# A change to a kernel

A Trainium2 kernel in raw Bass. Each change is traced through the code before it is run; then its result is given, and at the end why.

## The inputs

The reference program's inputs, by name, type and shape:

~~~text
x: float32 [16, 512, 128]
adj: float32 [512, 512]
L0_gnn_Wg0: float32 [128, 128]
L0_gnn_bg0: float32 [128]
L0_gnn_Wg1: float32 [128, 128]
L0_gnn_bg1: float32 [128]
L0_gnn_Wih: float32 [4, 512, 128]
L0_gnn_Whh: float32 [4, 512, 128]
L0_gnn_bih: float32 [4, 512]
L0_gnn_bhh: float32 [4, 512]
L1_gnn_alpha_train: float32 [512]
L1_gnn_w: float32 [128, 128]
L1_gnn_d: float32 [128]
L1_gnn_fc_in_w: float32 [128, 128]
L1_gnn_fc_in_b: float32 [128]
L2_gnn_W1: float32 [128, 128]
L2_gnn_b1: float32 [128]
L2_gnn_W2: float32 [128, 128]
L2_gnn_b2: float32 [128]
L3_gnn_W_lin: float32 [128, 128]
L3_gnn_W_val: float32 [128, 128]
L3_gnn_a: float32 [4, 32]
L3_gnn_W_out: float32 [128, 128]
L3_gnn_src: int32 [256]
L3_gnn_dst: int32 [256]
~~~

## The kernel

This version passes the check below. Parts that the changes do not touch are left out, as marked.

~~~python
from contextlib import ExitStack
import concourse.bass as bass
import numpy as np
from concourse import mybir
F32 = mybir.dt.float32
I32 = mybir.dt.int32
ALU = mybir.AluOpType
ACT = mybir.ActivationFunctionType
AX = mybir.AxisListType
ds = bass.ds
P = 128
N = 512
C = N // P
B = 16
D = 128
TINY = 1e-30
HOUSE = N - 2
class Link:
    def __init__(self, eng, sem, lag=0):
        self.eng, self.sem, self.lag, self.n = eng, sem, lag, 0
    def __call__(self, ins):
        self.n += 1
        ins.then_inc(self.sem, 1)
        if self.n > self.lag:
            self.eng.wait_ge(self.sem, self.n - self.lag)
    def start(self, ins):
        self.n += 1
        ins.then_inc(self.sem, 1)
    def wait(self, back=0):
        self.eng.wait_ge(self.sem, self.n - back)
    def flush(self):
        self.eng.wait_ge(self.sem, self.n)
    def now(self, ins):
        self.n += 1
        ins.then_inc(self.sem, 1)
        self.flush()
    def restart(self):
        self.eng.sem_clear(self.sem)
        self.n = 0
def magnitude(dve, out, x):
    return dve.scalar_tensor_tensor(out=out, in0=x, scalar=-1.0, in1=x, op0=ALU.mult, op1=ALU.max)
def take(eng, sem, n=1):
    eng.wait_ge(sem, n)
    eng.sem_inc(sem, -n)
def allocators(nc, ctx):
    def sb(name, shape, dt=F32):
        return ctx.enter_context(nc.sbuf_tensor(name, shape, dt))
    def ps(name, shape, dt=F32):
        return ctx.enter_context(nc.psum_tensor(name, shape, dt))
    def sem(name):
        return ctx.enter_context(nc.semaphore(name))
    return sb, ps, sem
def laplacian(nc, k, adj):
    with ExitStack() as ctx:
        sb, ps, sem = allocators(nc, ctx)
        sums = sb("sums", [P, 8, C])
        dsel = sb("dsel", [P, C, P])
        dinv_row = ps("dinv_row", [P, N])
        turned = ps("turned", [P, 2, N])
# ... lines 60 to 64 left out
        root_ready = sem("root_ready")
        diag_ready = sem("diag_ready")
        row_ready = sem("row_ready")
        dve_link = sem("lap_dve_link")
# ... lines 69 to 74 left out
        def _(pool):
            link = Link(pool, pool_link)
            link(pool.memset(k.ones[:], 1.0))
            pool.affine_select(out=k.ident[:], in_=k.ones[:], compare_op=ALU.is_equal, fill=0.0, base=0,
                               pattern=[[-1, P]], channel_multiplier=1).then_inc(consts, 1)
            pool.iota(k.iota[:], pattern=[[1, N]], base=0, channel_multiplier=0,
                      allow_small_or_imprecise_dtypes=True).then_inc(consts, 1)
            pool.iota(k.node[:], pattern=[[P, C]], base=0, channel_multiplier=1,
                      allow_small_or_imprecise_dtypes=True).then_inc(consts, 1)
        @block.tensor
        def _(pe):
# ... lines 86 to 95 left out
            for c in range(C):
                last = pe.matmul(dinv_row[:, c * P:(c + 1) * P], k.ones[:], dsel[:, c, :], start=True, stop=True)
            last.then_inc(row_ready, 1)
        @block.scalar
        def _(act):
            act.wait_ge(deg_ready, 1)
            act.activation(sums[:, 5, :], sums[:, 4, :], ACT.Sqrt).then_inc(root_ready, 1)
        @block.vector
        def _(dve):
            link = Link(dve, dve_link)
            rows, cols, diag, good, deg, root, inv, tmp = (sums[:, i, :] for i in range(8))
            dve.wait_ge(adj_loaded, 16)
            dve.wait_ge(consts, 3)
            link(dve.tensor_reduce(rows, k.adj[:], AX.X, ALU.add))
            for c in range(C):
                link(dve.tensor_tensor(dsel[:, c, :], k.adj[:, c, c * P:(c + 1) * P], k.ident[:], ALU.mult))
            link(dve.tensor_reduce(diag, dsel[:], AX.X, ALU.add))
# ... lines 113 to 116 left out
            link(dve.tensor_reduce(cols, k.adj_t[:], AX.X, ALU.add))
            link(dve.tensor_tensor(deg, rows, cols, ALU.add))
            link(dve.tensor_tensor(deg, deg, diag, ALU.subtract))
            link(dve.tensor_scalar(good, deg, 0.0, None, ALU.is_gt))
            link(dve.tensor_tensor(deg, deg, good, ALU.mult))
            link(dve.tensor_tensor(deg, deg, good, ALU.subtract))
            dve.tensor_scalar(deg, deg, 1.0, None, ALU.add).then_inc(deg_ready, 1)
            dve.wait_ge(root_ready, 1)
            link(dve.reciprocal(inv, root))
            link(dve.tensor_tensor(inv, inv, deg, ALU.mult))
            link(dve.tensor_tensor(root, root, inv, ALU.add))
            link(dve.tensor_scalar(root, root, 0.5, None, ALU.mult))
            link(dve.reciprocal(inv, root))
# ... lines 130 to 135 left out
            dve.wait_ge(row_ready, 1)
# ... lines 137 to 143 left out
NB = 32
def tridiagonal(nc, k):
    with ExitStack() as ctx:
        sb, ps, sem = allocators(nc, ctx)
        BF16 = mybir.dt.bfloat16
        PARTS = 3
        A = sb("A", [P, C, N])
# ... lines 151 to 158 left out
        xx_sum = sb("xx_sum", [P, 2])
# ... lines 160 to 163 left out
        prod = sb("prod_vw", [P, C, 2 * NB])
        corr = sb("corr", [P, C])
        prod2 = sb("prod2_vw", [P, C, 2 * NB])
        corr2 = sb("corr2", [P, C])
        ae = sb("ae", [P, C])
        ax = sb("ax", [P, C])
        side = sb("side", [P, C])
        te = sb("te", [P, C])
        masks = sb("masks", [P, 2, C])
        v_low = sb("v_low", [P, C])
# ... lines 174 to 176 left out
        root = sb("root", [P, 1])
        tiny = sb("tiny", [P, 1])
        sc = sb("sc", [P, 12])
        vw_t = sb("vw_t", [2 * NB, N])
        wv_t = sb("wv_t", [2 * NB, N])
        change = ps("change", [P, C, N])
        row_e = ps("row_e", [P, 2 * NB])
        coef = ps("coef", [P, 2 * NB])
        product = ps("product", [P, C, PARTS])
        totals = ps("totals", [P, 4])
        square, alpha, s, pv = (totals[:, i:i + 1] for i in range(4))
# ... lines 188 to 190 left out
        row_ready = sem("row_ready2")
        x_ready = sem("x_ready")
        coef_ready = sem("coef_ready")
        xx_ready = sem("xx_ready")
        sums_ready = sem("sums_ready")
        root_ready = sem("root_ready2")
        parts_ready = sem("parts_ready")
        product_ready = sem("product_ready")
        tau_ready = sem("tau_ready")
# ... lines 200 to 205 left out
        dve_link = sem("tri_dve_link")
# ... lines 207 to 209 left out
        sgn, q, nb, half, tau, tau2, hk, nv1, g = (sc[:, i:i + 1] for i in range(9))
        def panels(eng, panel):
            for c0 in range(C):
                whole = P // NB - (c0 == C - 1)
                with eng.Fori(0, whole) as i:
                    panel(c0, i * NB + c0 * P, NB)
            panel(C - 1, N - NB, HOUSE - (N - NB))
        def flat(ap):
            return ap.rearrange("p c o -> p (c o)")
        @block.gpsimd
        def _(pool):
            link = Link(pool, pool_link)
# ... lines 222 to 226 left out
            for t, value in ((k.refl, 0.0), (k.tau, 0.0), (k.off, 0.0), (tiny, TINY)):
                pool.memset(t[:], value).then_inc(set_up, 1)
        @block.tensor
        def _(pe):
            def panel(c0, base, steps):
                o = c0 * P
                take(pe, panel_clear)
                near = range(c0, min(c0 + 2, C))
                with pe.Fori(0, steps) as _:
                    take(pe, grown, 2)
                    take(pe, x_ready)
# ... lines 238 to 246 stand in the diff
                    last.then_inc(row_ready, 1)
                    take(pe, parts_ready)
                    for r in range(c0, C):
                        for c in range(c0, C):
                            for i in range(PARTS):
                                last = pe.matmul(product[:, r, :], parts[:, i, c, r * P:(r + 1) * P], x_parts[:, c, :],
                                                 start=(c == c0 and i == 0), stop=(c == C - 1 and i == PARTS - 1))
                    last.then_inc(product_ready, 1)
                    take(pe, pp_ready)
                    pe.matmul(totals[:, 2:4], k.ones[:], pp_sum[:], start=True, stop=True).then_inc(dot_ready, 1)
# ... lines 257 to 267 left out
            for c in range(C):
                pe.matmul(change[:, 0, c * P:(c + 1) * P], k.ones[:], first[:, c, 0:P], start=True, stop=True)
            pe.matmul(change[:, 1, 0:P], k.ones[:], first[:, 0, P:2 * P], start=True, stop=True).then_inc(set_up, 1)
        @block.scalar
        def _(act):
            link = Link(act, act_link)
            act.wait_ge(set_up, 5)
            def panel(c0, base, steps):
                v = xezv[:, 3, c0:C]
                with act.Fori(0, steps) as j:
                    row = base + j
                    take(act, sums_ready)
                    act.activation(root[:], square, ACT.Sqrt, bias=tiny[:]).then_inc(root_ready, 1)
                    take(act, tau_ready)
                    link(act.copy(wv[:, c0:C, ds(j + NB, 1)], v.unsqueeze(2)))
                    link(act.copy(vw[:, c0:C, ds(j, 1)], v.unsqueeze(2)))
                    link(act.activation(k.off[:, ds(row, 1)], nb, ACT.Copy, scale=-1.0))
                    link(act.copy(k.tau[:, ds(row, 1)], tau))
                    link(act.copy(k.refl[:, c0:C, ds(row, 1)], v.unsqueeze(2)))
                    act.nop().then_inc(v_spread, 1)
                    link.restart()
# ... lines 289 to 292 left out
        def _(dve):
            link = Link(dve, dve_link)
            dve.wait_ge(set_up, 5)
            link(dve.tensor_scalar(A[:], k.neg[:], -1.0, None, ALU.mult))
            link(dve.memset(xezv[:], 0.0))
            link.restart()
            def panel(c0, base, steps):
# ... lines 300 to 302 left out
                low, lower = (masks[:, i, c0:C] for i in range(2))
                live = vw[:, c0:C, :]
                a, a_rest = A[:, c0:C, o:N], rest[:, c0:C, o:N]
                a_parts = [parts[:, i, c0:C, o:N] for i in range(PARTS)]
                def wide(ap):
                    return ap.unsqueeze(1).broadcast_to([P, n, 2 * NB])
                link.start(dve.memset(vw[:], 0.0))
                link.start(dve.memset(wv[:], 0.0))
                link.start(dve.tensor_copy(e, flat(first[:, c0:C, ds(base, 1)])))
                link.start(dve.tensor_tensor(x, flat(A[:, c0:C, ds(base, 1)]), flat(below[:, c0:C, ds(base, 1)]), ALU.mult))
                link(dve.tensor_copy(a_parts[0], a))
                dve.nop().then_inc(grown, 2)
                dve.nop().then_inc(x_ready, 1)
                link(dve.tensor_tensor(a_rest, a, a_parts[0], ALU.subtract))
                link(dve.tensor_copy(a_parts[1], a_rest))
                link(dve.tensor_tensor(a_parts[2], a_rest, a_parts[1], ALU.subtract))
                dve.nop().then_inc(panel_clear, 1)
                link.restart()
                def step(j):
                    row = base + j
                    link.start(dve.tensor_tensor(xx[:, :, c0:C], xezv[:, 0:2, c0:C],
                                                 xezv[:, 0:1, c0:C].broadcast_to([P, 2, n]), ALU.mult))
                    link.start(dve.tensor_copy(x_parts[:, c0:C, 0], x))
                    link.wait(1)
                    dve.tensor_reduce(xx_sum[:], xx[:, :, c0:C], AX.X, ALU.add).then_inc(xx_ready, 1)
                    link.wait()
                    link(dve.tensor_tensor(x_rest[:, c0:C], x, x_parts[:, c0:C, 0], ALU.subtract))
                    link.start(dve.tensor_copy(x_parts[:, c0:C, 1], x_rest[:, c0:C]))
                    link.start(dve.tensor_copy(low, flat(below[:, c0:C, ds(row, 1)])))
# ... lines 332 to 372 stand in the diff
                    link(dve.tensor_tensor(p[:, c0:C], ax[:, c0:C], side[:, c0:C], ALU.add))
                    link(dve.tensor_tensor(pp[:, :, c0:C], xezv[:, 2:4, c0:C],
                                           p[:, c0:C].unsqueeze(1).broadcast_to([P, 2, n]), ALU.mult))
                    dve.tensor_reduce(pp_sum[:], pp[:, :, c0:C], AX.X, ALU.add).then_inc(pp_ready, 1)
                    link.start(dve.scalar_tensor_tensor(out=side[:, c0:C], in0=p[:, c0:C], scalar=tau, in1=lower,
                                                        op0=ALU.mult, op1=ALU.mult))
                    link.start(dve.scalar_tensor_tensor(out=tp[:, c0:C], in0=p[:, c0:C], scalar=tau, in1=low,
                                                        op0=ALU.mult, op1=ALU.mult))
                    link.wait(1)
                    link.start(dve.scalar_tensor_tensor(out=base_x[:, c0:C], in0=side[:, c0:C], scalar=nv1, in1=ae[:, c0:C],
                                                        op0=ALU.mult, op1=ALU.add))
                    link(dve.tensor_copy(e, flat(first[:, c0:C, ds(row + 1, 1)])))
                    take(dve, v_spread)
                    take(dve, dot_ready)
                    link.start(dve.tensor_tensor(hk, pv, tau2, ALU.mult))
                    link.start(dve.scalar_tensor_tensor(out=x, in0=v_low[:, c0:C], scalar=s, in1=base_x[:, c0:C],
                                                        op0=ALU.mult, op1=ALU.add))
                    link.wait(1)
                    for t, col in ((wv, j), (vw, j + NB)):
                        dve.scalar_tensor_tensor(out=flat(t[:, c0:C, ds(col, 1)]), in0=v, scalar=hk,
# ... lines 393 to 401 stand in the diff
                dve.tensor_copy(vw_t[:, o:N], change[0:2 * NB, 0, o:N]).then_inc(sides_ready, 1)
                take(dve, change_ready)
                link(dve.tensor_tensor(a, a, change[:, c0:C, o:N], ALU.subtract))
                link.restart()
            panels(dve, panel)
            for c in range(C):
                link(dve.tensor_tensor(first[:, c, 0:P], A[:, c, c * P:(c + 1) * P], k.ident[:], ALU.mult))
            link(dve.tensor_scalar(first[:, 0, P:2 * P], k.ident[:], A[:, C - 1, N - 2:N - 1], None, ALU.mult))
            dve.nop().then_inc(set_up, 1)
# ... lines 411 to 417 stand in the diff
def eigenvalues(nc, k):
    L = C * CUTS
    H = N // 2
    BF16 = mybir.dt.bfloat16
    EXPONENT, TOP = 0x7F800000, 0x7F000000
    with ExitStack() as ctx:
        sb, ps, sem = allocators(nc, ctx)
        rows = sb("rows2", [P, 2, H])
        off2 = sb("off2", [P, 2, H])
        span = sb("span", [P, N])
        bound = sb("bound", [P, 1])
        width = sb("width", [P, 1])
        steps = sb("steps", [P, CUTS])
        cut = sb("cut", [P, C, CUTS])
        term = sb("term", [P, 2, L])
        size2 = sb("size2", [P, 2, 2, L], I32)
        size = sb("size", [P, 2, L], I32)
        poly = sb("poly", [P, 2, 2, BLOCK + 2, L])
        prod = sb("prod", [P, 2, 2, BLOCK, L])
        sign = sb("signs", [P, 2, 2, BLOCK, L], BF16)
        identb = sb("identb", [P, P], BF16)
# ... lines 439 to 448 stand in the diff
        prod_free = sem("prod_free")
        sign_full = sem("sign_full")
# ... lines 451 to 456 stand in the diff
        flat = cut[:].rearrange("p g j -> p (g j)")
# ... lines 458 to 464 stand in the diff
                    pool.tensor_tensor(prod[:, b], poly[:, b, :, 1:BLOCK + 1, :], poly[:, b, :, 2:BLOCK + 2, :],
                                       ALU.mult).then_inc(prod_full, 1)
                    pool.drain().then_inc(poly_free, 1)
# ... lines 468 to 474 stand in the diff
                    act.activation(sign[:, b], prod[:, b], ACT.Sign).then_inc(sign_full, 1)
                    act.drain().then_inc(prod_free, 1)
        @block.tensor
# ... lines 478 to 484 stand in the diff
                    for b in range(2):
                        take(pe, sign_full)
                        for way in range(2):
                            last = pe.matmul(total[:], identb[:], sign[:, b, way].rearrange("p s l -> p (s l)"),
# ... lines 489 to 494 stand in the diff
            dve.memset(zero[:], 0.0).then_inc(set_up, 1)
            dve.tensor_copy(identb[:], k.ident[:]).then_inc(set_up, 1)
            link(dve.tensor_copy(rows[:, 0, :], k.diag[:, 0:H]))
            link(dve.tensor_copy(rows[:, 1, :], k.diag[:, H:N][:, ::-1]))
            link(dve.memset(off2[:], 0.0))
            for way, src in ((0, k.off[:, 0:H - 1]), (1, k.off[:, H:N - 1][:, ::-1])):
                link(dve.scalar_tensor_tensor(out=off2[:, way, 1:H], in0=src, scalar=-1.0, in1=src,
                                              op0=ALU.mult, op1=ALU.mult))
            link(magnitude(dve, span[:], k.diag[:]))
            link(magnitude(dve, k.work[:], k.off[:]))
            link(dve.tensor_tensor(span[:], span[:], k.work[:], ALU.add))
# ... lines 506 to 525 stand in the diff
                with dve.Fori(0, H // BLOCK // 2) as i:
                    for b in range(2):
                        for s in range(BLOCK):
                            row = i * (2 * BLOCK) + (b * BLOCK + s)
                            for way in range(2):
                                pair(dve.scalar_tensor_tensor(out=term[:, way, :], in0=flat, scalar=rows[:, way, ds(row, 1)],
                                                              in1=poly[:, b, way, s + 1, :], op0=ALU.subtract, op1=ALU.mult))
                            for way in range(2):
                                pair(dve.scalar_tensor_tensor(out=poly[:, b, way, s + 2, :], in0=poly[:, b, way, s, :],
                                                              scalar=off2[:, way, ds(row, 1)], in1=term[:, way, :],
                                                              op0=ALU.mult, op1=ALU.subtract))
                        pair.flush()
                        dve.nop().then_inc(poly_full, 1)
                        newest = poly[:, b, :, BLOCK:BLOCK + 2, :]
                        pair.now(dve.tensor_scalar(size2[:], newest.bitcast(I32), EXPONENT, None, ALU.bitwise_and))
                        pair.now(dve.tensor_tensor(size[:], size2[:, :, 0, :], size2[:, :, 1, :], ALU.max))
                        pair.now(dve.tensor_scalar(size[:], size[:], -1.0, float(TOP), ALU.mult, ALU.add))
                        take(dve, poly_free)
                        pair.now(dve.tensor_tensor(poly[:, 1 - b, :, 0:2, :], newest,
                                                   size[:].bitcast(F32).unsqueeze(2).broadcast_to([P, 2, 2, L]), ALU.mult))
                    pair.restart()
                p0, p1, r0, r1 = (poly[:, 0, way, s, :] for way in range(2) for s in range(2))
                e = k.off[:, H - 1:H]
# ... lines 549 to 552 left out
                link(dve.tensor_tensor(m[0], m[0], m[1], ALU.subtract))
                for j, y in ((0, m[0]), (1, r0), (2, p1), (3, r1)):
                    link(dve.tensor_scalar(m[j], y, 0.0, 2.0, ALU.is_ge, ALU.mult))
                    link(dve.tensor_scalar(m[j], m[j], -1.0, None, ALU.add))
                link(dve.tensor_tensor(m[0], m[0], m[2], ALU.mult))
                link(dve.tensor_tensor(m[0], m[0], m[3], ALU.subtract))
                link(dve.tensor_tensor(m[0], m[0], m[1], ALU.mult))
                take(dve, total_ready)
# ... lines 561 to 566 stand in the diff
                link(dve.scalar_tensor_tensor(out=k.lam[:], in0=moved[:], scalar=width[:], in1=k.lam[:],
                                              op0=ALU.mult, op1=ALU.add))
                link.restart()
            link(dve.tensor_scalar(width[:], width[:], 0.5, None, ALU.mult))
            link(dve.tensor_scalar(k.lam[:], k.lam[:], width[:], None, ALU.add))
def vectors(nc, k):
    with ExitStack() as ctx:
        sb, _, sem = allocators(nc, ctx)
# ... lines 575 to 583 left out
        root = sb("vroot", [P, C])
        s = sb("s", [P, 24, C])
        one = sb("one", [P, 16])
        root_ready = sem("vroot_ready")
# ... lines 588 to 590 left out
        dve_link = sem("vec_dve_link")
# ... lines 592 to 597 left out
        def _(act):
            act.wait_ge(norm_ready, 1)
            act.activation(root[:], norm[:], ACT.Sqrt).then_inc(root_ready, 1)
        @block.vector
        def _(dve):
            link = Link(dve, dve_link)
# ... lines 604 to 608 left out
            lam_all = k.lam[:].unsqueeze(1).broadcast_to([P, N, C])
            link(dve.tensor_tensor(piv[:, :, 0, :], k.diag[:].unsqueeze(2).broadcast_to([P, N, C]), lam_all, ALU.subtract))
            link(dve.tensor_tensor(piv[:, :, 1, :], k.diag[:, ::-1].unsqueeze(2).broadcast_to([P, N, C]), lam_all,
                                   ALU.subtract))
            link.restart()
            per = 7
            with dve.Fori(0, (N - 1) // per) as i:
                for j in range(per):
                    row = i * per + (j + 1)
                    link(dve.reciprocal(rec[:].rearrange("p t g -> p (t g)"),
                                        piv[:, ds(i * per + j, 1), :, :].rearrange("p o t g -> p (o t g)")))
                    for way in range(2):
                        here = piv[:, ds(row, 1), way, :].rearrange("p o g -> p (o g)")
                        dve.scalar_tensor_tensor(out=here, in0=rec[:, way, :], scalar=sq[:, ds(row, 1), way],
                                                 in1=here, op0=ALU.mult, op1=ALU.add).then_inc(dve_link, 1)
                        link.n += 1
                    link.flush()
                link.restart()
            top = piv[:, :, 0, :].rearrange("p k g -> p g k")
            bottom = piv[:, ::-1, 1, :].rearrange("p k g -> p g k")
            diag = k.diag[:].unsqueeze(1).broadcast_to([P, C, N])
            offs = k.off[:].unsqueeze(1).broadcast_to([P, C, N])
            link(dve.tensor_tensor(gam[:], top, bottom, ALU.add))
            link(dve.tensor_tensor(gam[:], gam[:], diag, ALU.subtract))
            for g in range(C):
                link(dve.tensor_scalar(gam[:, g, :], gam[:, g, :], k.lam[:, g:g + 1], None, ALU.add))
            link(magnitude(dve, gam[:], gam[:]))
            link(dve.tensor_reduce(low[:], gam[:], AX.X, ALU.min))
            for g in range(C):
                link(dve.tensor_scalar(mask[:, g, :], gam[:, g, :], low[:, g:g + 1], None, ALU.is_le))
# ... lines 639 to 643 left out
            link(dve.reciprocal(both, both))
            link(dve.scalar_tensor_tensor(out=up[:], in0=top, scalar=-1.0, in1=offs, op0=ALU.mult, op1=ALU.mult))
            link(dve.memset(down[:, :, 0:1], 0.0))
            link(dve.scalar_tensor_tensor(out=down[:, :, 1:N], in0=bottom[:, :, 1:N], scalar=-1.0,
                                          in1=k.off[:, 0:N - 1].unsqueeze(1).broadcast_to([P, C, N - 1]),
# ... lines 649 to 653 left out
            link(dve.tensor_tensor(k.vec[:], k.vec[:], mask[:], ALU.subtract))
            link(dve.tensor_tensor(gam[:], k.vec[:], k.vec[:], ALU.mult))
            dve.tensor_reduce(norm[:], gam[:], AX.X, ALU.add).then_inc(norm_ready, 1)
            dve.tensor_copy(one[:, 0:1], k.lam[:, C - 1:C]).then_inc(top_ready, 1)
            dve.wait_ge(root_ready, 1)
            link(dve.reciprocal(norm[:], root[:]))
            dve.wait_ge(tops_ready, 1)
            tol, se, ae = one[:, 2:3], one[:, 3:4], one[:, 4:5]
            link(dve.tensor_scalar(tol, one[:, 1:2], 1.0, 8.0 * 2.0 ** -24, ALU.add, ALU.mult))
            a, b, c, d, big, want, sign, c128, c384, t1, t2 = (s[:, j, :] for j in range(11))
            def join(m, c):
                link(dve.tensor_scalar(se, k.off[:, m - 1:m], 0.0, 2.0, ALU.is_ge, ALU.mult))
                link(dve.tensor_scalar(se, se, -1.0, None, ALU.add))
                link(dve.tensor_tensor(ae, se, k.off[:, m - 1:m], ALU.mult))
# ... lines 668 to 671 left out
                link(dve.tensor_tensor(d, a, b, ALU.subtract))
            def signs(out, x, factor=1.0):
                link(dve.tensor_scalar(out, x, 0.0, 2.0 * factor, ALU.is_ge, ALU.mult))
# ... lines 675 to 680 left out
            for m in SPLITS:
                join(m, c)
                link(magnitude(dve, d, d))
                link(dve.tensor_scalar(d, d, ae, 2.0 ** 0.5, ALU.mult, ALU.mult))
# ... lines 685 to 689 left out
                if m == N // 2:
                    link(magnitude(dve, t1, c))
                    link(dve.tensor_scalar(t1, t1, ae, 2.0 / N ** 0.5, ALU.mult, ALU.mult))
                    link(dve.tensor_scalar(t1, t1, tol, None, ALU.is_le))
                    link(dve.tensor_scalar(t2, k.lam[:], k.diag[:, m:m + 1], None, ALU.subtract))
                    link(magnitude(dve, t2, t2))
                    link(dve.tensor_scalar(one[:, 5:6], ae, 2.0, None, ALU.mult))
# ... lines 697 to 703 left out
                link(dve.tensor_tensor(want, want, sign, ALU.subtract))
# ... lines 705 to 709 left out
def back_transform(nc, k):
    LEVELS = 7
    with ExitStack() as ctx:
        sb, ps, sem = allocators(nc, ctx)
# ... lines 714 to 721 left out
        area = ps("area", [P, 4, N])
# ... lines 723 to 725 left out
        dve_link = sem("bt_dve_link")
        block = ctx.enter_context(nc.Block())
        @block.gpsimd
        def _(pool):
            pool.affine_select(out=upper[:], in_=k.ones[:], compare_op=ALU.is_gt, fill=0.0, base=0,
# ... lines 731 to 777 left out
        def _(dve):
# ... lines 779 to 784 left out
            chain = Link(dve, dve_link)
            for c in range(C):
                chain(dve.tensor_tensor(junk[:, c, :], k.tau[:, c * P:(c + 1) * P], k.ident[:], ALU.mult))
# ... lines 788 to 803 left out
            for j in range(1, LEVELS):
# ... lines 805 to 809 left out
                flat = inv[:].rearrange("p b m -> p (b m)")
# ... lines 811 to 828 left out
def load(nc, k, ins):
    with ExitStack() as ctx:
        sb, ps, sem = allocators(nc, ctx)
# ... lines 832 to 834 left out
        square = sb("square", [P, 4, D])
# ... lines 836 to 859 left out
        def _(pool):
# ... lines 861 to 867 left out
            pool.dma_start(k.alpha[:], ins["L1_gnn_alpha_train"].rearrange("(o n) -> o n", o=1)
                           .broadcast_to([P, N])).then_inc(vec, 16)
            for i, name in enumerate(("L3_gnn_src", "L3_gnn_dst")):
                pool.dma_start(k.edge_row[:, i, :], ins[name].rearrange("(o e) -> o e", o=1)
                               .broadcast_to([P, E])).then_inc(vec, 16)
            pool.wait_ge(vec, 16 * 12)
            pool.nop().then_inc(pool_link, 1)
# ... lines 875 to 900 left out
def graph_conv(nc, k):
    with ExitStack() as ctx:
        sb, ps, sem = allocators(nc, ctx)
# ... lines 904 to 984 left out
def lstms(nc, k):
    with ExitStack() as ctx:
        sb, ps, sem = allocators(nc, ctx)
# ... lines 988 to 999 left out
        dve_link = sem("lstm_dve_link")
# ... lines 1001 to 1006 left out
        def _(pe):
            for s, nb, nw in plan:
# ... lines 1009 to 1027 left out
                for slot in range(2):
                    take(pe, state_ready[slot])
                    pe.nop().then_inc(state_ready[slot], 1)
        @block.scalar
        def _(act):
            for slot in range(2):
                act.nop().then_inc(gates_read[slot], 1)
# ... lines 1035 to 1053 left out
        def _(dve):
            link = Link(dve, dve_link)
            for slot in range(2):
                dve.nop().then_inc(state_ready[slot], 1)
# ... lines 1058 to 1081 left out
def add_turned(nc, k):
    with ExitStack() as ctx:
        _, ps, sem = allocators(nc, ctx)
# ... lines 1085 to 1103 left out
def layer_norm(nc, k, tag, out=None):
    R = C * B
    with ExitStack() as ctx:
        sb, _, sem = allocators(nc, ctx)
        mean = sb("mean" + tag, [P, R])
        var = sb("var" + tag, [P, R])
        root = sb("root" + tag, [P, R])
# ... lines 1111 to 1114 left out
        root_ready = sem("root_ready" + tag)
        stored = sem("stored" + tag)
        dve_link = sem("ln_dve" + tag)
        block = ctx.enter_context(nc.Block())
        @block.scalar
        def _(act):
# ... lines 1121 to 1124 left out
            act.activation(root[:], var[:], ACT.Sqrt).then_inc(root_ready, 1)
        @block.vector
        def _(dve):
            link = Link(dve, dve_link)
            per = lambda t, c: t[:, c * B:(c + 1) * B]
            for c in range(C):
                link(dve.tensor_reduce(per(mean, c), k.x[:, c], AX.X, ALU.add))
                link(dve.tensor_scalar(per(mean, c), per(mean, c), 1.0 / D, None, ALU.mult))
                dve.tensor_tensor(k.x[:, c], k.x[:, c], per(mean, c).unsqueeze(2).broadcast_to([P, B, D]),
                                  ALU.subtract).then_inc(centred, 1)
# ... lines 1135 to 1138 left out
            dve.wait_ge(root_ready, 1)
# ... lines 1140 to 1144 left out
        def _(sp):
            if out is not None:
                for c in range(C):
                    sp.wait_ge(dve_link, 3 * C + 2 + c)
                    sp.dma_start(out[:, c * P:(c + 1) * P, :].rearrange("b p d -> p b d"), k.x[:, c]).then_inc(stored, 16)
                sp.wait_ge(stored, 16 * C)
def turn_x(nc, k):
    with ExitStack() as ctx:
        _, ps, sem = allocators(nc, ctx)
# ... lines 1154 to 1177 left out
def diffusion(nc, k):
    dt = 1.0 / STEPS
    from math import comb
    with ExitStack() as ctx:
        sb, ps, sem = allocators(nc, ctx)
        S = sb("S", [P, C, N])
        half = sb("half", [P, N])
# ... lines 1185 to 1197 left out
        dve_link = sem("df_dve")
# ... lines 1199 to 1260 left out
        def _(act):
            act.activation(half[:], k.alpha[:], ACT.Sigmoid).then_inc(sig, 1)
# ... lines 1263 to 1276 left out
        def _(pe):
            pe.wait_ge(dve_link, ready[1])
            pe.matmul(bank[:, 0, 0:D], k.sq_t[:, 0, :], scaled[:], start=True, stop=True).then_inc(pe_done, 1)
            for j in range(2, STEPS + 1):
                pe.wait_ge(dve_link, ready[j])
                pe.matmul(bank[:, j % 2, 0:D], W[:], power[:, j - 1, :], start=True, stop=True).then_inc(pe_done, 1)
            pe.wait_ge(dve_link, ready[STEPS + 2])
# ... lines 1284 to 1288 left out
            pe.wait_ge(dve_link, ready[STEPS + 3])
            def job(i, src, j, wait=True, last_round=False):
                nt, g = j % C, j // C
                if wait:
# ... lines 1293 to 1304 left out
            for j in range(16):
                job(STEPS, None, j, wait=(j >= 8))
# ... lines 1307 to 1312 left out
            for j in range(16):
                if j < 8:
                    job(0, 1, j, last_round=True)
                else:
                    take(pe, free[0])
                    job(0, 1, j, wait=False, last_round=True)
def spectral(nc, k):
    with ExitStack() as ctx:
        sb, ps, sem = allocators(nc, ctx)
# ... lines 1322 to 1398 left out
E = 256
HEADS = 4
EC = E // P
def attention(nc, k):
    DH = D // HEADS
    with ExitStack() as ctx:
        sb, ps, sem = allocators(nc, ctx)
# ... lines 1406 to 1418 left out
        pair = sb("pair", [P, 2, 2, E])
# ... lines 1420 to 1434 left out
        dve_link = sem("at_link")
# ... lines 1436 to 1537 left out
        def _(dve):
# ... lines 1539 to 1570 left out
            dve.nop().then_inc(to_act, 1)
# ... lines 1572 to 1583 left out
            for b in range(0, B, 2):
                theirs()
                flat = lrelu[:, b:b + 2, :].rearrange("p b e -> p (b e)")
# ... lines 1587 to 1611 left out
            dve.nop().then_inc(to_act, 1)
# ... lines 1613 to 1640 left out
        sb, _, sem = allocators(nc, ctx)
        k = Kept()
        k.ones = sb("ones", [P, P])
        k.ident = sb("ident", [P, P])
        k.iota = sb("iota", [P, N])
        k.node = sb("node", [P, C])
# ... lines 1647 to 1655 left out
            k.tau = sb("tau", [P, N])
# ... lines 1657 to 1659 left out
            k.lam = sb("lam", [P, C])
# ... lines 1661 to 1665 left out
        sb, _, sem = allocators(nc, ctx)
# ... lines 1667 to 1673 left out
        k.alpha = sb("alpha", [P, N])
# ... lines 1675 to 1692 left out
def kernel(**inputs):
# ... lines 1694 to 1699 left out
    for name in inputs:
        a = _np.ascontiguousarray(inputs[name])
        arrays[name + "_dram"] = a
        ins[name] = nc.dram_tensor(name + "_dram", a.shape, _mybir.dt.from_np(a.dtype), kind="ExternalInput").ap()
# ... lines 1704 to 1707 left out
~~~

## The check

Each version is built for the chip and then run in the instruction-level simulator with its race detector on. The run must end, and the outputs must be finite and agree with the reference within bounds. A version can fail by a data race, a semaphore race, a deadlock, NaN or inf, wrong values, a read of memory that it has not written, or a refusal by the build. The simulator fills memory that was never written with NaN and refuses most reads of bytes that still belong to an earlier tile. The race detector takes semaphore waits and drains, with what follows from them, as order. Queue order serves between TensorE's matmuls and transposes, except in the row-tile case below; on another engine it does not order a compute instruction's write after an earlier compute instruction's read, whatever the distance. It also counts as data races, when nothing orders them, two engines on one PSUM bank and 32-partition quadrant, reads included; two matmuls from different row tiles of one tiling mode into one bank and quadrant; and two Pool instructions in which different Q7 cores both read or both write the same 16 partitions, the cores being counted from each operand's start partition. A wait on an engine's compute instruction covers its earlier compute instructions. Most reads of SBUF or PSUM bytes last written under another tensor's name are refused, padding included.

## Change 1, to the kernel above

~~~diff
--- before.py
+++ after.py
@@ -238,9 +238,11 @@
                     for c in range(c0, C):
                         last = pe.matmul(coef[:], xezv[:, 0, c:c + 1].broadcast_to([P, P]), wv[:, c, :],
                                          start=(c == c0), stop=(c == C - 1))
+                        if c == min(c0 + 1, C - 1):
+                            take(pe, xx_ready)
+                            pe.matmul(totals[:, 0:2], k.ones[:], xx_sum[:], start=True, stop=True)\
+                                .then_inc(sums_ready, 1)
                     last.then_inc(coef_ready, 1)
-                    take(pe, xx_ready)
-                    pe.matmul(totals[:, 0:2], k.ones[:], xx_sum[:], start=True, stop=True).then_inc(sums_ready, 1)
                     for c in near:
                         last = pe.matmul(row_e[:], xezv[:, 1, c:c + 1].broadcast_to([P, P]), wv[:, c, :],
                                          start=(c == c0), stop=(c == near[-1]))
@@ -332,41 +334,42 @@
                     link.start(dve.tensor_copy(lower, flat(below[:, c0:C, ds(row + 1, 1)])))
                     link.wait(2)
                     dve.tensor_tensor(x_parts[:, c0:C, 2], x_rest[:, c0:C], x_parts[:, c0:C, 1], ALU.subtract)                        .then_inc(parts_ready, 1)
+                    take(dve, root_ready)
+                    link.start(dve.tensor_scalar(sgn, alpha, 0.0, 0.5, ALU.is_ge, ALU.subtract))
+                    link(dve.reciprocal(q, root[:]))
+                    link.start(dve.tensor_scalar(q, q, square, root[:], ALU.mult, ALU.add))
                     take(dve, coef_ready)
                     link.start(dve.tensor_tensor(prod2[:, c0:C, :], live, wide(coef[:]), ALU.mult))
-                    take(dve, root_ready)
-                    link.start(dve.tensor_scalar(sgn, alpha, 0.0, 0.5, ALU.is_ge, ALU.subtract))
-                    link.start(dve.reciprocal(q, root[:]))
-                    link.wait(2)
-                    link.start(dve.tensor_reduce(corr2[:, c0:C], prod2[:, c0:C, :], AX.X, ALU.add))
-                    link.wait(1)
-                    link.start(dve.tensor_scalar(q, q, square, root[:], ALU.mult, ALU.add))
-                    take(dve, row_ready)
-                    link.start(dve.tensor_tensor(prod[:, c0:C, :], live, wide(row_e[:]), ALU.mult))
                     link.wait(1)
                     link.start(dve.tensor_tensor(nb, q, sgn, ALU.mult))
                     link.wait(1)
-                    link.start(dve.tensor_reduce(corr[:, c0:C], prod[:, c0:C, :], AX.X, ALU.add))
+                    link.start(dve.tensor_reduce(corr2[:, c0:C], prod2[:, c0:C, :], AX.X, ALU.add))
                     link.wait(1)
                     link.start(dve.tensor_scalar(half, alpha, nb, square, ALU.mult, ALU.add))
                     link.start(dve.scalar_tensor_tensor(out=v, in0=e, scalar=nb, in1=x, op0=ALU.mult, op1=ALU.add))
-                    link.wait(2)
-                    link.start(dve.tensor_tensor(ae[:, c0:C], flat(A[:, c0:C, ds(row + 1, 1)]), corr[:, c0:C], ALU.subtract))
+                    take(dve, row_ready)
+                    link.start(dve.tensor_tensor(prod[:, c0:C, :], live, wide(row_e[:]), ALU.mult))
                     link.wait(2)
                     link.start(dve.tensor_scalar(half, half, TINY, None, ALU.max))
                     link.start(dve.tensor_scalar(nv1, alpha, nb, -1.0, ALU.add, ALU.mult))
                     link.wait(2)
+                    link.start(dve.tensor_reduce(corr[:, c0:C], prod[:, c0:C, :], AX.X, ALU.add))
+                    link.start(dve.reciprocal(tau, half))
+                    link.start(dve.tensor_tensor(v_low[:, c0:C], v, lower, ALU.mult))
+                    link.wait(2)
+                    link.start(dve.tensor_tensor(ae[:, c0:C], flat(A[:, c0:C, ds(row + 1, 1)]), corr[:, c0:C], ALU.subtract))
+                    link.wait(2)
+                    link.start(dve.scalar_tensor_tensor(out=tau2, in0=tau, scalar=-0.5, in1=tau, op0=ALU.mult, op1=ALU.mult))
+                    link.start(dve.tensor_scalar(te[:, c0:C], e, tau, None, ALU.mult))
+                    link.wait(2)
                     link.start(dve.scalar_tensor_tensor(out=side[:, c0:C], in0=ae[:, c0:C], scalar=nb, in1=corr2[:, c0:C],
                                                         op0=ALU.mult, op1=ALU.subtract))
-                    link.wait(2)
-                    link.start(dve.reciprocal(tau, half))
+                    link.wait(1)
+                    dve.nop().then_inc(tau_ready, 1)
+                    link.start(dve.scalar_tensor_tensor(out=g, in0=tau2, scalar=2.0, in1=nv1, op0=ALU.mult, op1=ALU.mult))
+                    link.wait(1)
                     link.start(dve.tensor_tensor(ae[:, c0:C], ae[:, c0:C], lower, ALU.mult))
-                    link.start(dve.tensor_tensor(v_low[:, c0:C], v, lower, ALU.mult))
-                    link.wait(2)
-                    link.start(dve.scalar_tensor_tensor(out=tau2, in0=tau, scalar=-0.5, in1=tau, op0=ALU.mult, op1=ALU.mult))
-                    link(dve.tensor_scalar(te[:, c0:C], e, tau, None, ALU.mult))
-                    dve.nop().then_inc(tau_ready, 1)
-                    link(dve.scalar_tensor_tensor(out=g, in0=tau2, scalar=2.0, in1=nv1, op0=ALU.mult, op1=ALU.mult))
+                    link.wait(1)
                     link(dve.scalar_tensor_tensor(out=z, in0=v, scalar=g, in1=te[:, c0:C], op0=ALU.mult, op1=ALU.subtract))
                     take(dve, product_ready)
                     link(dve.tensor_reduce(ax[:, c0:C], product[:, c0:C, :], AX.X, ALU.add))
@@ -393,9 +396,10 @@
                                                  in1=tp[:, c0:C], op0=ALU.mult, op1=ALU.add).then_inc(grown, 1)
                     link.wait()
                     dve.nop().then_inc(x_ready, 1)
-                with dve.Fori(0, steps // 2) as j:
-                    step(j * 2)
-                    step(j * 2 + 1)
+                unroll = 4 if steps % 4 == 0 else 2
+                with dve.Fori(0, steps // unroll) as j:
+                    for u in range(unroll):
+                        step(j * unroll + u)
                     link.restart()
                 take(dve, x_ready)
                 take(dve, turned_ready)
@@ -411,7 +415,7 @@
             dve.wait_ge(set_up, 7)
             link(dve.tensor_copy(k.diag[:], change[:, 0, :]))
             link(dve.tensor_copy(k.off[:, N - 2:N - 1], change[:, 1, P - 1:P]))
-ROUNDS = 7
+ROUNDS = 4
 CUTS = 15
 BLOCK = 8
 SPLITS = (N // 32, N // 16, N // 8, N // 4, N // 2)
@@ -439,10 +443,15 @@
         zero = sb("zero", [P, BLOCK * L], BF16)
         count = sb("count", [P, L])
         need = sb("need", [P, C])
+        need_row = sb("need_row", [P, N])
+        number = sb("number", [P, L])
+        whole = sb("whole", [P, 1])
+        passed = sb("passed", [P, 2, N])
         meet = sb("meet", [P, 4, L])
         fewer = sb("fewer", [P, C, CUTS])
         moved = sb("moved", [P, C])
         total = ps("total", [P, BLOCK * L])
+        all_passed = ps("all_passed", [P, C])
         poly_full = sem("poly_full")
         poly_free = sem("poly_free")
         prod_full = sem("prod_full")
@@ -451,6 +460,8 @@
         sign_free = sem("sign_free")
         total_clear = sem("total_clear")
         total_ready = sem("total_ready")
+        passed_ready = sem("passed_ready")
+        all_passed_ready = sem("all_passed_ready")
         set_up = sem("eig_set_up")
         dve_link = sem("eig_dve_link")
         block = ctx.enter_context(nc.Block())
@@ -458,7 +469,7 @@
         @block.gpsimd
         def _(pool):
             pool.nop().then_inc(poly_free, 2)
-            with pool.Fori(0, ROUNDS * H // BLOCK // 2) as _:
+            with pool.Fori(0, (1 + ROUNDS) * H // BLOCK // 2) as _:
                 for b in range(2):
                     take(pool, poly_full)
                     take(pool, prod_free)
@@ -468,7 +479,7 @@
         @block.scalar
         def _(act):
             act.nop().then_inc(prod_free, 2)
-            with act.Fori(0, ROUNDS * H // BLOCK // 2) as _:
+            with act.Fori(0, (1 + ROUNDS) * H // BLOCK // 2) as _:
                 for b in range(2):
                     take(act, prod_full)
                     take(act, sign_free)
@@ -478,7 +489,7 @@
         def _(pe):
             pe.nop().then_inc(sign_free, 2)
             pe.wait_ge(set_up, 2)
-            with pe.Fori(0, ROUNDS) as _:
+            def sweep():
                 take(pe, total_clear)
                 pe.matmul(total[:], identb[:], zero[:], start=True, stop=True, skip_group_check=True)
                 with pe.Fori(0, H // BLOCK // 2) as _:
@@ -489,6 +500,15 @@
                                              start=False, stop=True, skip_group_check=True)
                         last.then_inc(sign_free, 1)
                 pe.drain().then_inc(total_ready, 1)
+            sweep()
+            take(pe, passed_ready)
+            for g in range(C):
+                for h in range(2):
+                    last = pe.matmul(all_passed[:, g:g + 1], passed[:, h, g * P:(g + 1) * P], k.ones[:, 0:1],
+                                     start=(h == 0), stop=(h == 1))
+            last.then_inc(all_passed_ready, 1)
+            with pe.Fori(0, ROUNDS) as _:
+                sweep()
         @block.vector
         def _(dve):
             link = Link(dve, dve_link)
@@ -506,20 +526,21 @@
             link(dve.tensor_tensor(span[:, 1:N], span[:, 1:N], k.work[:, 0:N - 1], ALU.add))
             link(dve.tensor_reduce(bound[:], span[:], AX.X, ALU.max))
             link(dve.tensor_scalar(bound[:], bound[:], TINY, None, ALU.add))
-            link(dve.tensor_scalar(width[:], bound[:], 2.002, None, ALU.mult))
+            link(dve.tensor_scalar(width[:], bound[:], 2.002 / (P * L + 1), None, ALU.mult))
             link(dve.memset(k.lam[:], 0.0))
             link(dve.tensor_scalar(bound[:], bound[:], -1.0007, None, ALU.mult))
             link(dve.tensor_scalar(k.lam[:], k.lam[:], bound[:], None, ALU.add))
             link(dve.tensor_scalar(need[:], k.node[:], -2.0, float(N), ALU.mult, ALU.add))
+            link(dve.tensor_scalar(need_row[:], k.iota[:], -2.0, float(N), ALU.mult, ALU.add))
+            link(dve.memset(passed[:], 0.0))
+            link(dve.tensor_scalar(whole[:], k.node[:, 0:1], float(L), None, ALU.mult))
+            link(dve.tensor_scalar(number[:], k.iota[:, 1:L + 1], whole[:], None, ALU.add))
+            link(dve.tensor_scalar(flat, number[:], width[:], bound[:], ALU.mult, ALU.add))
             dve.nop().then_inc(total_clear, 1)
             take(dve, poly_free)
             link.restart()
             pair = Link(dve, dve_link, lag=1)
-            with dve.Fori(0, ROUNDS) as _:
-                link(dve.tensor_scalar(width[:], width[:], 1.0 / (CUTS + 1), None, ALU.mult))
-                link(dve.tensor_scalar(steps[:], k.iota[:, 1:CUTS + 1], width[:], None, ALU.mult))
-                link(dve.tensor_tensor(cut[:], steps[:].unsqueeze(1).broadcast_to([P, C, CUTS]),
-                                       k.lam[:].unsqueeze(2).broadcast_to([P, C, CUTS]), ALU.add))
+            def sweep():
                 link(dve.memset(poly[:, 0, :, 0, :], 0.0))
                 link(dve.memset(poly[:, 0, :, 1, :], 1.0))
                 link.restart()
@@ -561,6 +582,24 @@
                 link(dve.tensor_reduce(count[:], total[:].rearrange("p (s l) -> p l s", l=L), AX.X, ALU.add))
                 dve.nop().then_inc(total_clear, 1)
                 link(dve.tensor_tensor(count[:], count[:], m[0], ALU.add))
+            sweep()
+            pair = Link(dve, dve_link, lag=1)
+            for l in range(L):
+                pair(dve.scalar_tensor_tensor(out=passed[:, l % 2, :], in0=need_row[:], scalar=count[:, l:l + 1],
+                                              in1=passed[:, l % 2, :], op0=ALU.is_le, op1=ALU.add))
+            pair.flush()
+            dve.nop().then_inc(passed_ready, 1)
+            take(dve, all_passed_ready)
+            pair.now(dve.scalar_tensor_tensor(out=k.lam[:], in0=all_passed[:], scalar=width[:], in1=k.lam[:],
+                                              op0=ALU.mult, op1=ALU.add))
+            pair.restart()
+            with dve.Fori(0, ROUNDS) as _:
+                link(dve.tensor_scalar(width[:], width[:], 1.0 / (CUTS + 1), None, ALU.mult))
+                link(dve.tensor_scalar(steps[:], k.iota[:, 1:CUTS + 1], width[:], None, ALU.mult))
+                link(dve.tensor_tensor(cut[:], steps[:].unsqueeze(1).broadcast_to([P, C, CUTS]),
+                                       k.lam[:].unsqueeze(2).broadcast_to([P, C, CUTS]), ALU.add))
+                link.restart()
+                sweep()
                 link(dve.tensor_tensor(fewer[:], count[:].rearrange("p (g j) -> p g j", g=C),
                                        need[:].unsqueeze(2).broadcast_to([P, C, CUTS]), ALU.is_ge))
                 link(dve.tensor_reduce(moved[:], fewer[:], AX.X, ALU.add))
~~~

### Trace

1. The diff in order.
- PE in `tridiagonal`: the `totals[:, 0:2]` matmul and its `take(pe, xx_ready)` move inside the `coef` group.
- DVE `step`: the scalar chain is reordered over `sgn, q, nb, half, tau, tau2, nv1, g`, `prod/prod2`, `corr/corr2`, `ae`, `side`, `te` and `v_low`, with new `link.wait` counts. `tau_ready` and `root_ready` move.
- The step loop is unrolled by 4 or 2.
- `ROUNDS` goes from 7 to 4.
- `eigenvalues` gains SBUF `need_row, number, whole, passed`, PSUM `all_passed`, and semaphores `passed_ready, all_passed_ready`.
- Pool and ACT trips become `(1 + ROUNDS) * H // BLOCK // 2`.
- PE and DVE each call `sweep()` once, exchange `passed`/`all_passed`, then loop over `ROUNDS`.
- `width` is scaled by `P * L + 1`, and the first cuts come from `number`.

2. PE move: does a `start=True` on `totals` inside the open `coef` group clear its bits? PSUM tensors are `change` (4 banks), `row_e`, `coef`, `product` and `totals`. DVE reads `coef` while PE writes `row_e` in the version that passes, so these small tensors sit in separate banks; with 4 + 4 they fill exactly 8. As the Trainium skill's PSUM page states, `first_mm` clears only the bank it writes, so the `coef` sum survives. For c0=0 the insert falls at c=1. For c0=3, `min(4, 3)` = 3 places it after the last `coef` matmul, and `last` still names that matmul. It runs exactly once per step.

3. Can PE now block on `xx_ready`? DVE issues that `tensor_reduce ... then_inc(xx_ready, 1)` before any wait on `coef_ready` or `root_ready`, so no cycle forms. ACT reads `square` and DVE reads `alpha` in one bank; `take(dve, root_ready)` still precedes `sgn`, which orders the two reads.

4. DVE step, numbering link increments from the start of a step. xx 1, x_parts0 2, x_rest 3, x_parts1 4, low 5, lower 6. Then sgn 7 and q reciprocal 8, waited in full. q 9, prod2 10, `wait(1)` reaches 9. nb 11, `wait(1)` reaches 10. corr2 12, `wait(1)` reaches 11. half 13, v 14, prod 15, `wait(2)` reaches 13. half max 16, nv1 17, `wait(2)` reaches 15.

5. Next come `corr` 18, `link.start(dve.reciprocal(tau, half))` 19 and `v_low` 20, with no wait between them. `corr` needs prod 15, which is covered. `v_low` needs v 14, also covered. `tau` reads `half`, last written by 16 (`half max TINY`), and the strongest wait so far is 15. The old text had `side` and a further `link.wait(2)` here, which reached the max. So this read after write on DVE rests on queue order alone. The VectorE page says DRAIN does not make a same-engine read after write safe, though it measured one intervening op as removing the staleness; here 17 and 18 intervene. By semaphore order it is unordered.

6. Rest of the step. At 20, `wait(2)` reaches 18; ae 21, `wait(2)` reaches 19; tau2 22, te 23, `wait(2)` reaches 21; side 24, `wait(1)` reaches 23, so `tau_ready` covers tau and nb. g 25, `wait(1)` reaches 24, which protects the rewrite of `ae` at 26. `wait(1)` reaches 25 and z 27 waits for all. Only `half` is open.

7. Unroll: steps 32 gives 8 trips of 4. Steps 30 gives 30 % 4 = 2, so unroll 2 and 15 trips. The j values 0..29 match the PE and ACT loops. `link.wait()` closes each step before `link.restart()`.

8. Eigen trip counts: H//BLOCK//2 = 16, so Pool and ACT run 5·16 = 80 trips against one PE/DVE sweep plus four, 5·16. `total_clear` is incremented before the first sweep and once per sweep. Resolution: 7681·16^4 ≈ 5.0e8 against 16^7 ≈ 2.7e8, which is adequate. `number` reads `k.iota[:, 1:61]` and `whole` = 60·partition; both are written before use. `passed` is zeroed by memset.

9. Semaphore `dve_link` around the first sweep. `sweep` does two memsets and then `link.restart()`, so link.n = 0. The `pair` loop ends with `pair.restart()`, so the semaphore is 0. The tail then uses `link`: m[0] subtract 1, the four-way loop 8, three tensor_tensor 3, count reduce 1, count add 1. That is at least 14 printed (lines 549 to 552 are left out). Call it K. The hunk shows `link(... count, count, m[0] ...)` directly followed by `sweep()` and `pair = Link(dve, dve_link, lag=1)`; no clear stands between.

10. What do the waits of the new `pair` mean? pair.n starts at 0 while the semaphore holds K ≥ 14. For l=0, n=1 and no wait is made. For l=1, n=2 and `wait_ge 1` is already met by K. For l=2, `wait_ge 2` is met too, although it must prove that l=0 finished writing `passed[:, 0, :]`. A middle trip l=30 waits for 30, met once 30−K of these ops have finished. At the end `pair.flush()` waits for 60, met with 60−K done, so up to 14 or more accumulations may be outstanding.

11. Consequence: `dve.nop().then_inc(passed_ready, 1)` is a sequencer instruction and does not wait for engine completion. PE takes it and reads `passed` as stationary operand while the last DVE writes of both halves are not ordered before it. That is a cross-engine write and read with nothing between them.

12. Afterwards `pair.restart()` clears the semaphore but link.n is still K. The first `link(dve.tensor_scalar(width...))` in the ROUNDS loop waits for K+1 ≥ 15 with the semaphore at 1, so DVE would stop there for ever. The `pair.now` before it waits for 61, also met early, so the clear is not ordered after its own increment.

13. Operand legality: `passed[:, h, g*P:(g+1)*P]` against `k.ones[:, 0:1]` yields [P,1] in PSUM and sums over partitions. `scalar_tensor_tensor` with `all_passed` as its one PSUM tensor is allowed. `all_passed` accumulates per column with groups closed in order. Nothing there fails.

14. Weighing: the earliest fault is in `tridiagonal`, where `reciprocal(tau, half)` runs without a wait on the max. Next are the writes and reads of `passed` behind stale counts of `dve_link`. Later come the unordered clear and the certain stall on link.n. The data races precede the stall in execution, so the expected first failure is a data race, with a hang as the main alternative.

Verdict before the run: it fails with a data race (chance of passing: 3 in 100).

### Result

The version failed with a data race.

~~~text
RaceCondition: Single-core race (core 0)
READ(sc) without proper synchronization with prior op WRITE(sc) which is DVE instruction #66, but this READ is only synchronized with DVE instructions through #65.
Prior Instruction I-897 : DVE TensorScalarPtr wait:S[tri_dve_link]>=13 out=[dt.float32@sc_set+3:[[12, 128], [1, 1]]] in=[dt.float32@sc_set+3:[[12, 128], [1, 1]], 0.000000000000000000000000000001] op0=AluOpType.max reverse0=False op1=AluOpType.bypass reverse1=False apply_transpose=False is_tensor_scalar_addr=False is_scalar_tensor_tensor=False is_tensor_tensor_scan=False negate_second_output=False  update:S[tri_dve_link]++1
Current Instruction I-901 : DVE Reciprocal out=[dt.float32@sc_set+4:[[12, 128], [1, 1]]] in=[dt.float32@sc_set+3:[[12, 128], [1, 1]]]  update:S[tri_dve_link]++1
~~~

## Trying a fix

Step 5 found this: I-897 (#66) is the `max` on `half`, increment 16; I-901 is `reciprocal(tau, half)`, ordered only through #65, increment 15. A wait for 16 is needed. Steps 9 to 12's stale `dve_link` count also needs `link.restart()` after the first `sweep()`.

~~~diff
--- before.py
+++ after.py
@@ -355,4 +355,5 @@
                     link.wait(2)
                     link.start(dve.tensor_reduce(corr[:, c0:C], prod[:, c0:C, :], AX.X, ALU.add))
+                    link.wait(2)
                     link.start(dve.reciprocal(tau, half))
                     link.start(dve.tensor_tensor(v_low[:, c0:C], v, lower, ALU.mult))
@@ -584,4 +585,5 @@
                 link(dve.tensor_tensor(count[:], count[:], m[0], ALU.add))
             sweep()
+            link.restart()
             pair = Link(dve, dve_link, lag=1)
             for l in range(L):
~~~

After `corr`, increment 18, `link.wait(2)` reaches 16, so `tau` reads a finished `half`; no later count changes. The first sweep ends in a full wait, so the clear is safe, `pair` counts its 60 accumulations from zero, and `link` enters the rounds at zero. Both sweeps balance their semaphores. The remaining risk is numerical: four rounds after the shared cut search, or a wrong value that the races hid. A pass is likely. Chance of passing: 86 in 100.

The patched version passed the check.

The run confirms that with both hunks the whole version passes, its outputs within bounds with four rounds; it was not run on a chip. The patch cures the fault: `link.wait(2)` at 18 covers just through 16, the write that `tau` needs, and gives up only the unsafe overlap of the two. The `link.restart()` hunk was not tested alone; its need rests on the code. By the count, raising the cover to 16 right after `nv1` would also do; that was not run.

## Why change 1 failed

The rule comes from the check's text: a DVE read must be ordered after the last write by a wait or a drain, or by what follows from them, and here queue order did not serve. Before the change a `side` op and a second `link.wait(2)` stood before the reciprocal and reached the max.

The second fault (steps 9 to 12), which no run reached, has its own rule: a counter that starts at zero proves completion only on a cleared semaphore, and a clear must reset the `n` of every counter that goes on using it.

The VectorE page says DRAIN does not make a same-engine read after write safe, but one intervening DVE op removed the measured staleness. Two ops, `nv1` and `corr`, intervene here, so harm on a chip is unsettled (not run).

The trace in hindsight. The verdict before the run was right, and step 5 decided it.

One detail in step 10 is false: "`wait_ge 2` is met too, although it must prove that l=0 finished". Proving l=0 is the job of `wait_ge 1`, issued after l=1 and before l=2; `wait_ge 2` stands for l=1.

Step 2's separate banks are an inference, with lines 188 to 190 left out; K in step 9 depends on lines 549 to 552, though any K above zero makes the counts stale.

Step 12's "with the semaphore at 1" goes too far by the counts alone for the first trip of the ROUNDS loop. The wait for 61 is met once 61−K of the new operations are done, so up to K increments may land after the clear, and if all K did, the wait for K+1 would be met on that first trip.

To carry over. When DVE ops are reordered under counted waits such as `link.wait(2)`, renumber the increments and check that the wait before each reader reaches its last writer, in-place updates like the max on `half` included. When a second counter that starts at zero takes over a semaphore, check that the semaphore was cleared first and, if the old counter goes on being used, that its `n` was reset too.
